# A change to a kernel

A Trainium2 kernel in raw Bass. Each change is traced through the code before it is run; then its result is given, and at the end why.

## The inputs

From the reference program:

~~~python
kernel_name = 'mk_sandwich_d1_jaxref_r8_2ba04a'
_drawn_inputs = setup_inputs
def setup_inputs(seed: int=0):
    np.random.seed(seed)
    _w = jnp.asarray
    def _L0_attn_setup():
        import jax, jax.numpy as jnp
        import numpy as np
        DIM = 512
        N_HEADS = 32
        N_KV_HEADS = 8
        HEAD_DIM = DIM // N_HEADS
        N_REP = N_HEADS // N_KV_HEADS
        THETA = 10000.0
        B, S = (4, 128)
        def _rope_cos_sin(seq_len):
            freqs = 1.0 / THETA ** (jnp.arange(0, HEAD_DIM, 2, dtype=jnp.float32) / HEAD_DIM)
            t = jnp.arange(seq_len, dtype=jnp.float32)
            ang = jnp.outer(t, freqs)
            return (jnp.cos(ang), jnp.sin(ang))
        def _apply_rope(x, cos, sin):
            xr = x[..., 0::2]
            xi = x[..., 1::2]
            c = cos[None, :, None, :]
            s = sin[None, :, None, :]
            out_r = xr * c - xi * s
            out_i = xr * s + xi * c
            return jnp.stack([out_r, out_i], axis=-1).reshape(x.shape)
        key = jax.random.key(seed)
        ks = jax.random.split(key, 5)
        sc = 1.0 / np.sqrt(DIM).astype(np.float32)
        x = jax.random.normal(ks[0], (B, S, DIM), jnp.float32)
        wq = jax.random.normal(ks[1], (DIM, N_HEADS * HEAD_DIM), jnp.float32) * sc
        wk = jax.random.normal(ks[2], (DIM, N_KV_HEADS * HEAD_DIM), jnp.float32) * sc
        wv = jax.random.normal(ks[3], (DIM, N_KV_HEADS * HEAD_DIM), jnp.float32) * sc
        wo = jax.random.normal(ks[4], (N_HEADS * HEAD_DIM, DIM), jnp.float32) * sc
        return {'x': x, 'wq': wq, 'wk': wk, 'wv': wv, 'wo': wo}
    _L0_attn_in = _L0_attn_setup()
    def _L0_ffn_setup():
        import jax, jax.numpy as jnp
        import numpy as np
        BATCH, TOK, DIM, OUT = (4, 256, 512, 512)
        E, R, TOP_K = (8, 16, 2)
        SCALING = 16.0 / R
        key = jax.random.key(seed)
        ks = jax.random.split(key, 6)
        return {'x': jax.random.normal(ks[0], (BATCH, TOK, DIM), dtype=jnp.float32), 'W_base': jax.random.normal(ks[1], (OUT, DIM), dtype=jnp.float32) / np.sqrt(DIM), 'b_base': jax.random.normal(ks[2], (OUT,), dtype=jnp.float32) * 0.01, 'W_gate': jax.random.normal(ks[3], (E, DIM), dtype=jnp.float32) * 0.01, 'A': jax.random.normal(ks[4], (E, R, DIM), dtype=jnp.float32) / np.sqrt(DIM), 'B': jax.random.normal(ks[5], (OUT, OUT // OUT * R * 0 + R), dtype=jnp.float32)[None].repeat(E, 0) * 0.0 + jax.random.normal(ks[5], (E, OUT, R), dtype=jnp.float32) * 0.02}
    _L0_ffn_in = _L0_ffn_setup()
    _d = {'L0_attn_x': _L0_attn_in['x'], 'L0_attn_wq': _L0_attn_in['wq'], 'L0_attn_wk': _L0_attn_in['wk'], 'L0_attn_wv': _L0_attn_in['wv'], 'L0_attn_wo': _L0_attn_in['wo'], 'L0_ffn_W_base': _L0_ffn_in['W_base'], 'L0_ffn_b_base': _L0_ffn_in['b_base'], 'L0_ffn_W_gate': _L0_ffn_in['W_gate'], 'L0_ffn_A': _L0_ffn_in['A'], 'L0_ffn_B': _L0_ffn_in['B']}
    _x0 = _d['L0_attn_x']
    _d['L0_attn_x'] = jax.random.normal(jax.random.fold_in(jax.random.key(seed), 1), (4, 256, 512), dtype=_x0.dtype)
    del _x0
    return _d
def setup_inputs(seed=0):
    import zlib
    import numpy as np
    out = dict(_drawn_inputs(seed))
    spreads = {}
    factors = {'L0_ffn_b_base': 8.0}
    for name, (base, spread) in spreads.items():
        noise = np.random.default_rng([zlib.crc32(name.encode()), seed]).standard_normal(out[name].shape)
        drawn = base * np.exp(spread * noise) if base else spread * noise
        out[name] = jnp.asarray(drawn.astype(out[name].dtype))
    for name, factor in factors.items():
        out[name] = (out[name] * factor).astype(out[name].dtype)
    return out
~~~

## The kernel

This version passes the check below. Parts that the changes do not touch are left out, as marked.

~~~python
from contextlib import ExitStack
import numpy as np
import concourse.bass as bass
from concourse import mybir
F32 = mybir.dt.float32
F32R = mybir.dt.float32r
BF16 = mybir.dt.bfloat16
U32 = mybir.dt.uint32
ALU = mybir.AluOpType
ACT = mybir.ActivationFunctionType
AX = mybir.AxisListType
P = 128
BATCH, SEQ, DIM = 4, 256, 512
HEADS, KV_HEADS, HEAD_DIM = 32, 8, 16
REP = HEADS // KV_HEADS
FREQS = HEAD_DIM // 2
EXPERTS, RANK = 8, 16
EPS = 1e-5
TOKENS = BATCH * SEQ
TILES = TOKENS // P
KC = DIM // P
HALF = TOKENS // 2
GROUP_KV = 4
GROUP_HEADS = GROUP_KV * REP
GROUPS = BATCH * KV_HEADS // GROUP_KV
UNITS = BATCH * KV_HEADS
PARTS = 3
MAX_PARTS = 2
RUNS = ((0, 3), (3, 2), (5, 1))
TERMS = 6
SROWS = TERMS * HEAD_DIM
TROWS = SROWS + MAX_PARTS
RING = 4
PRING = 8
ST_LAG = 9
MAX_LAG = 6
PV_LAG = 14
STEPS = 4 * (GROUPS - 1) + PV_LAG + 3
VECTOR_OUT = 5
EARLY = {UNITS + ST_LAG - 1: 0, STEPS - 2: 1}
EARLY_OUT = {UNITS + 1: 0, UNITS + ST_LAG - 1: 1}
# ... lines 42 to 44 left out
SPLIT_WEIGHTS = {15 + j: j for j in range(8)}
CAT = DIM + EXPERTS * RANK + EXPERTS
CATH = CAT // 2
YB = DIM - CATH
MASKED = -(2.0 ** 127)
def build(nc, x, wq, wk, wv, wo, wcat, lora_b, bias, tables, ident, maskq, iota, out):
    ctx = ExitStack()
    with ctx:
        place = {}
        def sb(name, shape, dt=F32):
            place[name] = nc.sbuf_base
            return ctx.enter_context(nc.sbuf_tensor(name, shape, dt))
        def over(name, shape, region, column):
            return nc.alloc_sbuf_tensor_at(name, shape, F32R, offset=place[region] + 4 * column)
        def sem(name):
            return ctx.enter_context(nc.semaphore(name))
# ... lines 61 to 123 left out
        ps = ctx.enter_context(nc.psum_tensor("ps", [P, 8, 512], F32))
        q_scr = nc.dram_tensor("q_scr", [2, SROWS, GROUP_HEADS, TOKENS], BF16, kind="Internal").ap()
        k_scr = nc.dram_tensor("k_scr", [2, SROWS, KV_HEADS, HALF], BF16, kind="Internal").ap()
        o_scr = nc.dram_tensor("o_scr", [GROUPS, P, REP * SEQ], F32, kind="Internal").ap()
        r_scr = nc.dram_tensor("r_scr", [GROUPS, 64, 64], F32, kind="Internal").ap()
# ... lines 129 to 206 left out
        SETS = [(0, 0), "K", (0, 1), (1, 0), (1, 1)]
        SET_BANKS = [(2, 3), (4, 5), (6, 7), (2, 3), (4, 5)]
        set_of = {s: i for i, s in enumerate(SETS)}
        WRITES_Q = WRITES_K = 16 * 2 * len(RUNS)
        quarters = [(w[:, j, :], h[:, j, :], l[:, j, :]) for w, h, l in ((wo_sb, wo_h, wo_l), (wcat_sb, wcat_h, wcat_l))
                    for j in range(4)]
        def wait_o(engine, count):
            late = count - 2 * VECTOR_OUT
            engine.wait_ge(o_ready[late > 0], late if late > 0 else count)
        def copy_o(engine, copy, gi, qt):
            engine.wait_ge(o_psum, 2 * gi + qt + 1)
            if gi >= 2 and qt == 0:
                engine.wait_ge(o_stored[gi % 2], 16 * (gi // 2))
            copy(o_sb[:, gi % 2, :, qt * P:(qt + 1) * P], ps[:, 6 + qt, :].rearrange("p (r n) -> p r n", r=REP))\
                .then_inc(o_ready[gi >= VECTOR_OUT], 1)
        block = ctx.enter_context(nc.Block())
        @block.sync
        def _(sp):
# ... lines 225 to 241 left out
            def write_q(i):
                half, g = SETS[i]
                dst = q_scr[g].rearrange("(s i f) h n -> i (f h) s n", s=TERMS, i=2)
                for ri in range(2):
                    if i == 4:
                        sp.wait_ge(late_low, ri + 1)
                    else:
                        sp.wait_ge(part_l[ri], i + 1)
                    sp.wait_ge(part_m, 2 * i + 1 + ri)
                    for first, count in RUNS:
                        sp.dma_start(dst[ri, :, first:first + count, half * HALF:(half + 1) * HALF],
                                     parts[:, i % 2, ri, 0:count, :]).then_inc(scr_written[i], 16)
# ... lines 254 to 264 left out
                    rows = parts[half * 64:half * 64 + 64, i % 2, ri, part:part + 1, :]
                    sp.dma_start(dst[ri, :, first:first + count, :], rows.broadcast_to([64, count, HALF]))\
                        .then_inc(k_written[half], 16)
            def wait_ring(gi):
                if gi >= RING:
                    sp.wait_ge(t_psum, 2 * GROUP_KV * (gi - RING + 1))
                elif gi >= 2:
                    sp.wait_ge(xnt_psum, TILES)
            def load_q(gi):
                b, g = divmod(gi, 2)
                sp.wait_ge(scr_written[set_of[b // 2, g]], WRITES_Q)
                wait_ring(gi)
                sp.dma_start(qst[0:SROWS, gi % RING, :, :], q_scr[g, :, :, b * SEQ:(b + 1) * SEQ])\
                    .then_inc(qk_loaded[gi % RING], 16)
            def load_k(gi):
                b, g = divmod(gi, 2)
                sp.wait_ge(k_written[b // 2], WRITES_K)
                wait_ring(gi)
                sp.dma_start(kst[0:SROWS, gi % RING, :, :],
                             k_scr[b // 2, :, g * GROUP_KV:(g + 1) * GROUP_KV, (b % 2) * SEQ:(b % 2 + 1) * SEQ])\
                    .then_inc(qk_loaded[gi % RING], 16)
            def stack_max(gi):
                sp.wait_ge(mrow_ready, gi + 1)
                for part in range(MAX_PARTS):
                    sp.dma_start(qst[SROWS + part:SROWS + part + 1, gi % RING, :, :],
                                 mrow[part * GROUP_HEADS:(part + 1) * GROUP_HEADS, gi % 2, :])\
                        .then_inc(mrow_stacked[gi % 2], 16)
            def send_out(gi):
                wait_o(sp, 2 * gi + 2)
                sp.dma_start(o_scr[gi], o_sb[:, gi % 2, :, :].rearrange("p r n -> p (r n)"))\
                    .then_inc(o_stored[gi % 2], 16)
            def fetch_out(gi):
                b, g = divmod(gi, 2)
                rows = slice(64 * g, 64 * g + 64)
                src = o_scr[gi].rearrange("(j e) n -> j e n", j=GROUP_KV)
                sp.wait_ge(o_stored[gi % 2], 16 * (gi // 2 + 1))
                if gi >= 2:
                    sp.wait_ge(rden_ready, gi - 1)
                sp.dma_start(den_pk[rows, :], src[:, HEAD_DIM, :].rearrange("j (c n) -> j c n", n=64))\
                    .then_inc(den_loaded[gi % 4], 16)
                sp.dma_start(attn_t[rows, b, :], src[:, 0:HEAD_DIM, :]).then_inc(num_loaded[gi % 4], 16)
            def store_rden(gi):
                sp.wait_ge(rden_ready, gi + 1)
                sp.dma_start(r_scr[gi], rden_pk[64 * (gi % 2):64 * (gi % 2) + 64, :]).then_inc(rden_stored[gi % 2], 16)
            def spread_rden(gi):
                b, g = divmod(gi, 2)
                sp.wait_ge(rden_stored[g], 16 * (b + 1))
                if b >= 1:
                    sp.wait_ge(attn_ready, b)
                src = r_scr[gi].rearrange("(j c) n -> j (c n)", j=GROUP_KV)
                sp.dma_start(rden_bc[64 * g:64 * g + 64, :],
                             src.unsqueeze(1).broadcast_to([GROUP_KV, HEAD_DIM, REP * SEQ])).then_inc(rden_loaded[gi % 4], 16)
            write_q(0)
            load_q(0)
            load_q(2)
            for part in range(PARTS):
                for half in range(2):
                    write_k(part, half)
            load_k(0)
            load_k(1)
            write_q(2)
            load_q(1)
            load_k(2)
            load_k(3)
            load_q(3)
            write_q(3)
            for n in range(MAX_LAG, STEPS + 5):
                for lag, count, what in ((MAX_LAG, GROUPS, stack_max), (PV_LAG + 3, GROUPS, send_out),
                                         (PV_LAG + 4, GROUPS, fetch_out), (PV_LAG + 6, GROUPS, store_rden),
                                         (PV_LAG + 7, GROUPS, spread_rden)):
                    gi, r = divmod(n - lag, 4)
                    if r == 0 and 0 <= gi < count:
                        what(gi)
                if n == WRITE_4:
                    write_q(4)
                gi, r = divmod(n - ST_LAG - 4, 4)
                if r == 0 and 0 <= gi < GROUPS - RING:
                    load_k(gi + RING)
                    load_q(gi + RING)
            for t in range(TILES):
                if t < TILES - 1:
                    sp.wait_ge(out_ready, t + 1)
                else:
                    sp.wait_ge(last_ready, 1)
                sp.dma_start(out[t * P:(t + 1) * P, :], out_sb[:, t % 2, :]).then_inc(out_stored[t % 2], 16)
            for i in range(2):
                sp.wait_ge(out_stored[i], 16 * TILES // 2)
        @block.gpsimd
        def _(pool):
            pool.memset(eps_sb[:, :], EPS).then_inc(pool_const, 1)
            pool.memset(v_aug[:, :, :, :], 0.0).then_inc(pool_const, 1)
            pool.wait_ge(pool_const, 2)
            pool.memset(v_aug[:, :, :, HEAD_DIM:HEAD_DIM + 1], 1.0).then_inc(pool_const, 1)
            pool.wait_ge(pool_const, 3)
            pool.memset(kst[SROWS:TROWS, :, :, :], 1.0).then_inc(pool_const, 1)
            pool.wait_ge(pool_const, 4)
            for i in range(len(SETS) - 1):
                a = i % 2
                pool.wait_ge(rope_mul, i + 1)
                if i >= 2:
                    pool.wait_ge(part_l[1], i - 1)
                    pool.wait_ge(part_h, 2 * (i - 2) + 2)
                pool.tensor_tensor(rot[:, a, 1, :], rope_t[:, a, 2, :], rope_t[:, a, 3, :], ALU.add).then_inc(rot_i, 1)
                pool.wait_ge(rot_i, i + 1)
                pool.wait_ge(part_h, 2 * i + 2)
                pool.tensor_tensor(resid[:, a, 1, :], rot[:, a, 1, :], parts[:, a, 1, 0, :], ALU.subtract)\
                    .then_inc(resid1[1], 1)
                pool.wait_ge(resid1[1], i + 1)
                pool.wait_ge(part_m, 2 * i + 2)
                pool.tensor_tensor(parts[:, a, 1, 2, :], resid[:, a, 1, :], parts[:, a, 1, 1, :], ALU.subtract)\
                    .then_inc(part_l[1], 1)
            def rotate_late():
                cos, sin = (tab_sb[:, j, :].unsqueeze(1).broadcast_to([P, 2, SEQ]) for j in range(2))
                re, im = (late_set[:, i, :].rearrange("p (b n) -> p b n", b=2) for i in range(2))
                pool.wait_ge(late_copied, 2)
                for j, (val, table) in enumerate(((re, cos), (im, sin), (re, sin), (im, cos))):
                    pool.tensor_tensor(late_mul[:, j, :].rearrange("p (b n) -> p b n", b=2), val, table, ALU.mult)\
                        .then_inc(late_multiplied, 1)
                for i, op in enumerate((ALU.subtract, ALU.add)):
                    pool.wait_ge(late_multiplied, 2 * i + 2)
                    pool.tensor_tensor(late_rot[:, i, :], late_mul[:, 2 * i, :], late_mul[:, 2 * i + 1, :], op)\
                        .then_inc(late_rotated, 1)
            def leave_late():
                for i in range(2):
                    pool.wait_ge(late_rotated, i + 1)
                    pool.wait_ge(part_h, 2 * 4 + 1 + i)
                    pool.tensor_tensor(late_resid[i], late_rot[:, i, :], parts[:, 0, i, 0, :], ALU.subtract)\
                        .then_inc(late_left, 1)
            def low_late():
                for i in range(2):
                    pool.wait_ge(late_left, i + 1)
                    pool.wait_ge(part_m, 2 * 4 + 1 + i)
                    pool.tensor_tensor(parts[:, 0, i, 2, :], late_resid[i], parts[:, 0, i, 1, :], ALU.subtract)\
                        .then_inc(late_low, 1)
            def divide(b):
                for g in range(2):
                    pool.wait_ge(num_loaded[(2 * b + g) % 4], 16 * (b // 2 + 1))
                    pool.wait_ge(rden_loaded[(2 * b + g) % 4], 16 * (b // 2 + 1))
                pool.tensor_tensor(attn_t[:, b, :], attn_t[:, b, :], rden_bc[:, :], ALU.mult).then_inc(attn_ready, 1)
            def attn_low_part(b):
                pool.wait_ge(attn_high, b + 1)
                pool.tensor_tensor(attn_l[:, b, :], attn_t[:, b, :], attn_h[:, b % 2, :].bitcast(F32), ALU.subtract)\
                    .then_inc(attn_low, 1)
            def residuals(s):
                t5 = s - 5
                if 0 <= t5 < TILES - 1:
                    pool.wait_ge(z2_ready, t5 + 1)
                    if t5 >= 2:
                        pool.wait_ge(out_stored[t5 % 2], 16 * (t5 // 2))
                    pool.tensor_tensor(out_sb[:, t5 % 2, :], x_sb[:, t5, :], z2[:, t5 % 2, :], ALU.add)\
                        .then_inc(out_ready, 1)
                if s < TILES:
                    pool.wait_ge(z1_ready, s + 1)
                    pool.tensor_tensor(x_sb[:, s, :], x_sb[:, s, :], z1[:, s % 2, :], ALU.add).then_inc(x1_ready, 1)
            for n in range(STEPS):
                u = n - ST_LAG
                if 0 <= u < UNITS:
                    pool.wait_ge(exp_done, 2 * u + 2)
                    blocks = probs[:, u % PRING, 0:3:2, :].rearrange("p a (r q) -> p a r q", r=REP)
                    pool.affine_select(out=blocks, in_=blocks, compare_op=ALU.is_ge, fill=0.0, base=0,
                                       pattern=[[0, 2], [0, REP], [1, P]], channel_multiplier=-1)\
                        .then_inc(probs_masked, 1)
                if n == ROTATE_4:
                    rotate_late()
                if n == SPLIT_HIGH_4:
                    leave_late()
                if n == SPLIT_MIDDLE_4:
                    low_late()
                if n in EARLY:
                    residuals(EARLY[n])
                b, r = divmod(n - PV_LAG - 12, 8)
                if r == 0 and 0 <= b < BATCH - 1:
                    divide(b)
                if r == 2 and 0 <= b < BATCH - 2:
                    attn_low_part(b)
                if n in SPLIT_WEIGHTS:
                    j = SPLIT_WEIGHTS[n]
                    pool.wait_ge(weight_high, j + 1)
                    whole, high, low = quarters[j]
                    pool.tensor_tensor(low, whole, high.bitcast(F32), ALU.subtract).then_inc(weight_low, 1)
            for s in range(2, TILES + 5):
                residuals(s)
                if s == 3:
                    divide(BATCH - 1)
                if s in (2, 4):
                    attn_low_part(BATCH - 3 + s // 2)
        @block.scalar
        def _(act):
            act.wait_ge(pool_const, 1)
            def bring_table(k, t):
                nc.scalar.activation(unused[:, k, t:t + 1], eps_sb[:, 0:1], (ACT.Exp, ACT.Sqrt)[k])
            bring_table(1, TILES)
            def sqrt(k, t):
                act.wait_ge(var_ready[k], t + 1)
                nc.scalar.activation(std[:, k, t:t + 1], mv[:, k, t, 1:2], ACT.Sqrt, bias=eps_sb[:, 0:1])\
                    .then_inc(std_ready[k], 1)
            def copy_xnt(t):
                act.wait_ge(xnt_psum, t + 1)
                nc.scalar.copy(xn_t[:, :, t * P:(t + 1) * P], ps[:, t % 2, :].rearrange("p (c n) -> p c n", c=KC))\
                    .then_inc(xnt_ready, 1)
            def split_high(i):
                a = i % 2
                for ri, ready in enumerate((rot_r, rot_i)):
                    if i == 4:
                        act.wait_ge(late_rotated, ri + 1)
                    else:
                        act.wait_ge(ready, i + 1)
                    if i >= 2:
                        if SETS[i - 2] == "K":
                            act.wait_ge(k_written[0], WRITES_K)
                            act.wait_ge(k_written[1], WRITES_K)
                        else:
                            act.wait_ge(scr_written[i - 2], WRITES_Q)
                    nc.scalar.copy(parts[:, a, ri, 0, :], (late_rot if i == 4 else rot[:, a])[:, ri, :])\
                        .then_inc(part_h, 1)
            def split_middle(i):
                a = i % 2
                for ri in range(2):
                    if i == 4:
                        act.wait_ge(late_left, ri + 1)
                    else:
                        act.wait_ge(resid1[ri], i + 1)
                    nc.scalar.copy(parts[:, a, ri, 1, :], late_resid[ri] if i == 4 else resid[:, a, ri, :])\
                        .then_inc(part_m, 1)
            def copy_v(g):
                act.wait_ge(v_psum, g + 1)
                act.wait_ge(pool_const, 3)
                for i in range(4):
                    last = nc.scalar.copy(v_aug[:, 4 * g + i, :, 0:HEAD_DIM],
                                          ps[:, 6 + g, i * P:(i + 1) * P].rearrange("p (h d) -> p h d", d=HEAD_DIM))
                last.then_inc(v_ready, 1)
            sqrt(0, 0)
            for t in range(1, 4):
                sqrt(0, t)
                copy_xnt(t - 1)
            sqrt(0, 4)
            copy_xnt(3)
# ... lines 502 to 512 left out
            def normalise(k, t, dst, src, ready):
                nc.scalar.activation(dst, src, ACT.Identity, scale=rstd[:, k, t:t + 1],
                                     bias=nmr[:, k, t:t + 1]).then_inc(ready, 1)
            def attn_high_part(b):
                act.wait_ge(attn_ready, b + 1)
                if b == 0:
                    act.wait_ge(late_rotated, 2)
                if b >= 2:
                    act.wait_ge(wo_psum, 2 * (b - 2) + 2)
                    act.wait_ge(attn_high, b)
                nc.scalar.copy(attn_h[:, b % 2, :], attn_t[:, b, :]).then_inc(attn_high, 1)
            def high_of_transpose(t):
                act.wait_ge(xn1t_psum, t + 1)
                if t >= 2:
                    act.wait_ge(cat_psum, t - 1)
                nc.scalar.copy(xn1_h[:, t % 2, :, :], ps[:, 2, :].rearrange("p (c n) -> p c n", c=KC))\
                    .then_inc(xn1_high, 1)
            def tile_step(s):
                t1, t2, t3, t4, t5 = (s - lag for lag in range(1, 6))
                if 0 <= t2 < TILES and s >= TILES:
                    high_of_transpose(t2)
                if 0 <= t3 < TILES:
                    act.wait_ge(gap_ready, t3 + 1)
                    nc.scalar.activation(gate[:, t3 % 2, 1:2], gate[:, t3 % 2, 0:1], ACT.Exp).then_inc(gexp_ready, 1)
                    bring_table(1, t3)
                if 0 <= t2 < TILES and s < TILES:
                    high_of_transpose(t2)
                if 0 <= t5 < TILES - 1:
                    act.wait_ge(scaled[3], t5 + 1)
                    if t5 >= 2:
                        act.wait_ge(out_ready, t5 - 1)
                    normalise(3, t5, z2[:, t5 % 2, :], y_sb[:, t5 % 2, :], z2_ready)
                if 0 <= t1 < TILES:
                    sqrt(2, t1)
                if s < TILES:
                    sqrt(1, s)
                    act.wait_ge(scaled[1], s + 1)
                    if s >= 2:
                        act.wait_ge(x1_ready, s - 1)
                    normalise(1, s, z1[:, s % 2, :], ps[:, (s + 1) % 2, :], z1_ready)
                if 0 <= t3 < TILES:
                    act.wait_ge(hwt_psum, t3 + 1)
                    if t3 >= 2:
                        act.wait_ge(y_psum, t3 - 1)
                    nc.scalar.copy(hw_t[:, t3 % 2, :], ps[:, 3, 0:P]).then_inc(hwt_ready, 1)
                if 0 <= t4 < TILES:
                    sqrt(3, t4)
                if 0 <= t2 < TILES:
                    bring_table(0, t2)
            for n in range(STEPS):
                u = n - ST_LAG
                if 0 <= u < UNITS:
                    act.wait_ge(t_psum, 2 * u + 1)
                    if u == 0:
                        act.wait_ge(proj_psum, len(SETS))
                        act.wait_ge(v_psum, 2)
                    if u == 2:
                        act.wait_ge(rot_r, 4)
                        act.wait_ge(rot_i, 4)
                    if u == 5:
                        act.wait_ge(part_l[0], 4)
                        act.wait_ge(part_l[1], 4)
                    if u >= PRING:
                        act.wait_ge(o_psum, 2 * ((u - PRING) // 4 + 1))
                    nc.scalar.activation(probs[:, u % PRING, 0, :], ps[:, 3, :], ACT.Exp,
                                         scale=float(HEAD_DIM) ** -0.5).then_inc(exp_done, 1)
                    act.wait_ge(t_psum, 2 * u + 2)
                    nc.scalar.activation(probs[:, u % PRING, 1:3, :], ps[:, 4:6, :], ACT.Exp,
                                         scale=float(HEAD_DIM) ** -0.5).then_inc(exp_done, 1)
                gi, r = divmod(n - MAX_LAG, 4)
                if r == 0 and 0 <= gi < GROUPS:
                    act.wait_ge(mt_psum, gi + 1)
                    if gi >= 2:
                        act.wait_ge(mrow_stacked[gi % 2], 16 * MAX_PARTS * (gi // 2))
                    nc.scalar.copy(mrow[0:MAX_PARTS * GROUP_HEADS, gi % 2, :],
                                   ps[0:MAX_PARTS * GROUP_HEADS, 0, 0:P].bitcast(BF16)).then_inc(mrow_ready, 1)
                gi, r = divmod(n - PV_LAG, 4)
                if r in (0, 2) and 0 <= gi < VECTOR_OUT:
                    copy_o(act, nc.scalar.copy, gi, r // 2)
                if n in SPLIT_WEIGHTS:
                    j = SPLIT_WEIGHTS[n]
                    if j == 0:
                        act.wait_ge(late_loaded, 80)
                    if j == 4:
                        act.wait_ge(scr_written[3], WRITES_Q)
                        act.wait_ge(scr_written[4], WRITES_Q)
                    whole, high, low = quarters[j]
                    nc.scalar.copy(high, whole).then_inc(weight_high, 1)
                if n == PV_LAG + 13:
                    attn_high_part(0)
                if n == ROTATE_4:
                    act.wait_ge(proj_psum, len(SETS))
                    for i in range(2):
                        nc.scalar.copy(late_set[:, i, :], ps[:, SET_BANKS[4][i], :]).then_inc(late_copied, 1)
                if n == SPLIT_HIGH_4:
                    split_high(4)
                if n == SPLIT_MIDDLE_4:
                    split_middle(4)
                if n in EARLY:
                    tile_step(EARLY[n])
            for s in range(2, TILES + 5):
                tile_step(s)
                if s in (2, 4):
                    attn_high_part(BATCH - 3 + s // 2)
        @block.vector
        def _(dve):
            chained = [0]
            def link(*instructions):
                for ins in instructions:
                    ins.then_inc(dve_chain, 1)
                chained[0] += len(instructions)
                dve.wait_ge(dve_chain, chained[0])
            def ln_stats(k, t, src):
                link(nc.vector.bn_stats(stats[:, k, t, :], src))
                nc.vector.bn_aggr(mv[:, k, t, :], stats[:, k, t, :]).then_inc(var_ready[k], 1)
            def ln_scale(k, t):
                dve.wait_ge(std_ready[k], t + 1)
                link(nc.vector.reciprocal(rstd[:, k, t:t + 1], std[:, k, t:t + 1]))
                nc.vector.scalar_tensor_tensor(out=nmr[:, k, t:t + 1], in0=mv[:, k, t, 0:1], scalar=-1.0,
                                               in1=rstd[:, k, t:t + 1], op0=ALU.mult, op1=ALU.mult)\
                    .then_inc(scaled[k], 1)
            def ln_apply(k, t, dst, src):
                return nc.vector.tensor_scalar(dst, src, mv[:, k, t, 0:1], rstd[:, k, t:t + 1],
                                               ALU.subtract, ALU.mult)
            def input_norm(t):
                ln_scale(0, t)
                ln_apply(0, t, xn_sb[:, t, :], x_sb[:, t, :]).then_inc(xn_ready, 1)
            for t in range(TILES):
                dve.wait_ge(x_loaded[t], 16)
                ln_stats(0, t, x_sb[:, t, :])
                if t >= 1:
                    input_norm(t - 1)
            input_norm(TILES - 1)
            dve.wait_ge(ident_loaded, 16)
            dve.wait_ge(mask_loaded, 16)
            nc.vector.tensor_copy(ident_bf[:, :], ident_sb[:, :]).then_inc(bf_const, 1)
            nc.vector.tensor_copy(mask_bf[:, :, :], mask_f[:, :].unsqueeze(1).broadcast_to([P, REP, P]))\
                .then_inc(bf_const, 1)
            dve.wait_ge(tab_loaded, 16)
            def rope(i, step):
                a = i % 2
                if step == 0:
                    tab = 2 if SETS[i] == "K" else 0
                    cos, sin = (tab_sb[:, tab + j, :].unsqueeze(1).broadcast_to([P, 2, SEQ]) for j in range(2))
                    re, im = (ps[:, bank, :].rearrange("p (b n) -> p b n", b=2) for bank in SET_BANKS[i])
                    dve.wait_ge(proj_psum, i + 1)
                    if i >= 2:
                        dve.wait_ge(rot_r, i - 1)
                        dve.wait_ge(rot_i, i - 1)
                    for j, (val, table) in enumerate(((re, cos), (im, sin), (re, sin), (im, cos))):
                        last = nc.vector.tensor_tensor(rope_t[:, a, j, :].rearrange("p (b n) -> p b n", b=2), val,
                                                       table, ALU.mult)
                    last.then_inc(rope_mul, 1)
                elif step == 1:
                    dve.wait_ge(rope_mul, i + 1)
                    if i >= 2:
                        dve.wait_ge(part_l[0], i - 1)
                    nc.vector.tensor_tensor(rot[:, a, 0, :], rope_t[:, a, 0, :], rope_t[:, a, 1, :], ALU.subtract)\
                        .then_inc(rot_r, 1)
                    dve.wait_ge(part_h, 2 * i + 1)
                    nc.vector.tensor_tensor(resid[:, a, 0, :], rot[:, a, 0, :], parts[:, a, 0, 0, :], ALU.subtract)\
                        .then_inc(resid1[0], 1)
                else:
                    dve.wait_ge(resid1[0], i + 1)
                    dve.wait_ge(part_m, 2 * i + 1)
                    nc.vector.tensor_tensor(parts[:, a, 0, 2, :], resid[:, a, 0, :], parts[:, a, 0, 1, :],
                                            ALU.subtract).then_inc(part_l[0], 1)
# ... lines 680 to 682 left out
            rope(3, 0)
            def invert(gi):
                rows = slice(64 * (gi % 2), 64 * (gi % 2) + 64)
                dve.wait_ge(den_loaded[gi % 4], 16 * (gi // 4 + 1))
                if gi >= 2:
                    dve.wait_ge(rden_stored[gi % 2], 16 * (gi // 2))
                nc.vector.reciprocal(rden_pk[rows, :], den_pk[rows, :]).then_inc(rden_ready, 1)
            def gating_choice(t):
                ga = gate[:, t % 2, :]
                logits = ps[:, 5 + 2 * (t % 2), YB + EXPERTS * RANK:CATH]
                dve.wait_ge(cat_psum, t + 1)
                link(nc.vector.tensor_copy(ga[:, 48:56], logits))
                link(nc.vector.max(ga[:, 8:16], ga[:, 48:56]))
                nc.vector.tensor_tensor(ga[:, 0:1], ga[:, 9:10], ga[:, 8:9], ALU.subtract).then_inc(gap_ready, 1)
                link(nc.vector.max_index(gate_i[:, t % 2, :], ga[:, 8:16], ga[:, 48:56]))
                link(nc.vector.tensor_copy(ga[:, 16:18], gate_i[:, t % 2, 0:2]))
# ... lines 699 to 716 left out
            def add_bias(t):
                xb = 4 + 2 * (t % 2)
                dve.wait_ge(y_psum, t + 1)
                if t >= 2:
                    dve.wait_ge(z2_ready, t - 1)
                nc.vector.tensor_tensor(y_sb[:, t % 2, 0:CATH], ps[:, xb, 0:CATH], bias_sb[:, 0:CATH], ALU.add)
                nc.vector.tensor_tensor(y_sb[:, t % 2, CATH:DIM], ps[:, xb + 1, 0:YB], bias_sb[:, CATH:DIM],
                                        ALU.add).then_inc(y_ready, 1)
            def tile_step(s):
                t1, t2, t3, t4 = (s - lag for lag in range(1, 5))
                if 0 <= t3 < TILES:
                    gating_choice(t3)
                if t3 == TILES - 1:
                    gating_weights(t3)
                if 0 <= t4 < TILES:
                    add_bias(t4)
                if 0 <= t1 < TILES:
                    dve.wait_ge(x1_ready, t1 + 1)
                    ln_stats(2, t1, x_sb[:, t1, :])
                if 0 <= t3 < TILES - 1:
                    gating_weights(t3)
                if s < TILES:
                    dve.wait_ge(wo_psum, s + 1)
                    ln_stats(1, s, ps[:, (s + 1) % 2, :])
                if 0 <= t2 < TILES:
                    dve.wait_ge(xn1_high, t2 + 1)
                    if t2 >= 2:
                        dve.wait_ge(cat_psum, t2 - 1)
                    nc.vector.tensor_tensor(xn1_l[:, t2 % 2, :, :], ps[:, 2, :].rearrange("p (c n) -> p c n", c=KC),
                                            xn1_h[:, t2 % 2, :, :].bitcast(F32), ALU.subtract).then_inc(xn1_low, 1)
                if s < TILES:
                    ln_scale(1, s)
                if 0 <= t1 < TILES:
                    ln_scale(2, t1)
                    if t1 >= 2:
                        dve.wait_ge(xn1t_psum, t1 - 1)
                    ln_apply(2, t1, xn1_sb[:, t1 % 2, :], x_sb[:, t1, :]).then_inc(xn1_ready, 1)
                if 0 <= t4 < TILES:
                    dve.wait_ge(y_ready, t4 + 1)
                    ln_stats(3, t4, y_sb[:, t4 % 2, :])
                    if t4 < TILES - 1:
                        ln_scale(3, t4)
                    else:
                        dve.wait_ge(std_ready[3], TILES)
                        link(nc.vector.reciprocal(rstd[:, 3, t4:t4 + 1], std[:, 3, t4:t4 + 1]))
                        dve.wait_ge(out_ready, t4 - 1)
                        link(ln_apply(3, t4, z2[:, t4 % 2, :], y_sb[:, t4 % 2, :]))
                        dve.wait_ge(out_stored[t4 % 2], 16 * (t4 // 2))
                        nc.vector.tensor_tensor(out_sb[:, t4 % 2, :], x_sb[:, t4, :], z2[:, t4 % 2, :], ALU.add)\
                            .then_inc(last_ready, 1)
            for n in range(STEPS):
                gi, k = divmod(n, GROUP_KV)
                if n < UNITS:
                    heads = slice(k * REP, (k + 1) * REP)
                    dve.wait_ge(s0_psum, n + 1)
                    nc.vector.tensor_reduce(nmax[:, gi % 2, 0, heads], ps[:, 0, :].rearrange("p (r k) -> p r k", r=REP),
                                            AX.X, ALU.max, negate=True).then_inc(s0_free, 1)
                    dve.wait_ge(s12_psum, n + 1)
                    nc.vector.tensor_reduce(nmax[:, gi % 2, 1, heads],
                                            ps[:, 1:3, :].rearrange("p a (r k) -> p r a k", r=REP),
                                            AX.XY, ALU.max, negate=True).then_inc(s12_free, 1)
                if k == 0 and 1 <= gi <= GROUPS:
                    full = nmax[:, (gi - 1) % 2, :, :]
                    high, low = (nmax_p[:, :, j, :] for j in range(MAX_PARTS))
                    dve.wait_ge(s12_free, n)
                    if gi >= 2:
                        dve.wait_ge(mt_psum, gi - 1)
                    link(nc.vector.tensor_copy(high, full))
                    nc.vector.tensor_tensor(low, full, high, ALU.subtract).then_inc(nmax_split, 1)
                if n in ROPE_3:
                    rope(3, ROPE_3[n])
                if n == PV_LAG + 21:
                    dve.wait_ge(attn_ready, 2)
                    dve.wait_ge(attn_high, 1)
                    nc.vector.tensor_copy(attn_h[:, 1, :], attn_t[:, 1, :]).then_inc(attn_high, 1)
                gi, r = divmod(n - PV_LAG, 4)
                if r in (0, 2) and VECTOR_OUT <= gi < GROUPS:
                    copy_o(dve, nc.vector.tensor_copy, gi, r // 2)
                gi, r = divmod(n - PV_LAG - 6, 4)
                if r == 0 and 0 <= gi < GROUPS - 1:
                    invert(gi)
                if n in EARLY:
                    tile_step(EARLY[n])
            dve.wait_ge(late_loaded, 80)
            for s in range(2, TILES + 4):
                tile_step(s)
                if s == 2:
                    invert(GROUPS - 1)
        @block.tensor
        def _(pe):
            pe.wait_ge(ident_loaded, 16)
            def turn_x(t):
                pe.wait_ge(xn_ready, t + 1)
                if t >= 2:
                    pe.wait_ge(xnt_ready, t - 1)
                for c in range(KC):
                    last = nc.tensor.transpose(ps[:, t % 2, c * P:(c + 1) * P], xn_sb[:, t, c * P:(c + 1) * P],
                                               ident_sb[:, :])
                last.then_inc(xnt_psum, 1)
            def project(i, first=0, count=2 * KC):
                if i >= 3:
                    pe.wait_ge(rope_mul, i - 2)
                if SETS[i] == "K":
                    pe.wait_ge(wk_loaded, 16)
                    pe.wait_ge(xnt_ready, TILES)
                    for ri in range(2):
                        for c in range(KC):
                            for half in range(2):
                                last = nc.tensor.matmul(ps[64 * half:64 * half + 64, SET_BANKS[i][ri], :],
                                                        wk_sb[:, c, 64 * ri:64 * ri + 64],
                                                        xn_t[:, c, half * HALF:(half + 1) * HALF],
                                                        start=(c == 0), stop=(c == KC - 1))
                else:
                    half, g = SETS[i]
                    pe.wait_ge(wq_loaded[g], 16)
                    if i == 2:
                        pe.wait_ge(v_ready, 2)
                    pe.wait_ge(xnt_ready, 4 * half + 4)
                    for m in range(first, first + count):
                        ri, c = divmod(m, KC)
                        col = (2 * g + ri) * P
                        last = nc.tensor.matmul(ps[:, SET_BANKS[i][ri], :], wq_sb[:, c, col:col + P],
                                                xn_t[:, c, half * HALF:(half + 1) * HALF],
                                                start=(c == 0), stop=(c == KC - 1))
                if first + count == 2 * KC:
                    last.then_inc(proj_psum, 1)
            def project_v(t):
                pe.wait_ge(wv_loaded, 16)
                pe.wait_ge(xnt_ready, t + 1)
                for c in range(KC):
                    last = nc.tensor.matmul(ps[:, 6 + t // 4, (t % 4) * P:(t % 4 + 1) * P],
                                            xn_t[:, c, t * P:(t + 1) * P], wv_sb[:, c, :],
                                            start=(c == 0), stop=(c == KC - 1))
                if t % 4 == 3:
                    last.then_inc(v_psum, 1)
            def turn_and_project_v(first):
                for t in range(first, first + 4):
                    turn_x(t)
                    if t > first:
                        project_v(t - 1)
                project_v(first + 3)
            turn_and_project_v(0)
            project(0)
            turn_and_project_v(4)
            for i in range(1, 4):
                project(i)
            project(4, 0, 2 * KC - sum(MATMULS_4))
            def scores(n):
                gi, k = divmod(n, GROUP_KV)
                slot = gi % RING
                if k == 0:
                    pe.wait_ge(qk_loaded[slot], 32 * (gi // RING + 1))
                if n == 0:
                    pe.wait_ge(bf_const, 2)
# ... lines 871 to 873 left out
                else:
                    pe.wait_ge(s0_free, n)
                gj, r = divmod(n - MAX_LAG - 1, 4)
                if r == 0 and 0 <= gj < GROUPS:
                    pe.wait_ge(mrow_ready, gj + 1)
                nc.tensor.matmul(ps[:, 0, :], ident_bf[:, :], mask_bf[:, :, :].rearrange("p r k -> p (r k)"),
# ... lines 880 to 886 left out
            def scores_more(n):
                gi, k = divmod(n, GROUP_KV)
                slot = gi % RING
                if n >= 1:
# ... lines 891 to 900 left out
            def turn_max(gi, n):
                pe.wait_ge(nmax_split, gi + 1)
                pe.wait_ge(s0_free, min(n + 1, UNITS))
                for qt in range(2):
                    last = nc.tensor.transpose(ps[0:MAX_PARTS * GROUP_HEADS, 0, qt * 64:(qt + 1) * 64].bitcast(BF16),
                                               nmax_p[:, qt, :, :].rearrange("p a h -> p (a h)"), ident_bf[:, :])
                last.then_inc(mt_psum, 1)
            def scores_t(u):
                gi, k = divmod(u, GROUP_KV)
                slot = gi % RING
                if k == 0:
# ... lines 912 to 914 left out
                for j, (kt, qt) in enumerate(((0, 0), (0, 1), (1, 1))):
                    if u >= 1 and j < 2:
                        pe.wait_ge(exp_done, 2 * u - 1 + j)
                    last = nc.tensor.matmul(ps[:, 3 + j, :], kst[0:TROWS, slot, k, kt * P:(kt + 1) * P],
# ... lines 919 to 922 left out
            def attend(gi, piece):
                b, g = divmod(gi, 2)
                qt, kt = ((0, 0), (1, 0), (1, 1))[piece]
                pe.wait_ge(probs_masked, 4 * gi + 4)
                if gi >= 1 and kt == 0:
                    wait_o(pe, 2 * gi - 1 + qt)
                for j in range(GROUP_KV):
# ... lines 930 to 936 left out
            def project_out(t):
# ... lines 938 to 940 left out
                if t == 1:
                    pe.wait_ge(mrow_ready, GROUPS)
                pe.wait_ge(attn_low, t // 2 + 1)
                if t >= 2:
# ... lines 945 to 953 left out
            def turn_mid(t):
                pe.wait_ge(xn1_ready, t + 1)
                if t >= 1:
                    pe.wait_ge(xn1_low, t)
                for c in range(KC):
                    last = nc.tensor.transpose(ps[:, 2, c * P:(c + 1) * P], xn1_sb[:, t % 2, c * P:(c + 1) * P],
                                               ident_sb[:, :])
                last.then_inc(xn1t_psum, 1)
            def base_down_router(t, term):
# ... lines 963 to 969 left out
                for hf in range(2):
                    for c in range(KC):
                        last = nc.tensor.matmul(ps[:, 4 + 2 * (t % 2) + hf, 0:CATH], act_part[:, t % 2, c, :],
                                                w[:, c, hf * CATH:(hf + 1) * CATH], start=(term == 0 and c == 0),
                                                stop=(term == 2 and hf == 1 and c == KC - 1), skip_group_check=True)
                if term == 2:
                    last.then_inc(cat_psum, 1)
            def turn_hw(t):
                pe.wait_ge(hw_ready, t + 1)
                if t >= 1:
                    pe.wait_ge(hwt_ready, t)
                nc.tensor.transpose(ps[:, 3, 0:P], hw[:, t % 2, :], ident_sb[:, :]).then_inc(hwt_psum, 1)
            def up_projection(t):
                pe.wait_ge(hwt_ready, t + 1)
                nc.tensor.matmul(ps[:, 4 + 2 * (t % 2), 0:CATH], hw_t[:, t % 2, :], lora_b_sb[:, 0:CATH],
                                 start=False, stop=True, skip_group_check=True)
                nc.tensor.matmul(ps[:, 5 + 2 * (t % 2), 0:YB], hw_t[:, t % 2, :], lora_b_sb[:, CATH:DIM],
                                 start=False, stop=True, skip_group_check=True).then_inc(y_psum, 1)
            def tile_step(s):
                t2, t3 = s - 2, s - 3
                if s == 2:
                    project_out(s)
                    pe.wait_ge(exp_done, 2 * UNITS)
                    wait_o(pe, 2 * GROUPS)
                if 0 <= t2 < TILES:
                    turn_mid(t2)
                if 3 <= s < TILES:
                    project_out(s)
                if 0 <= t2 < TILES:
                    base_down_router(t2, 0)
                if 0 <= t3 < TILES:
                    turn_hw(t3)
                if 0 <= t2 < TILES:
                    base_down_router(t2, 1)
                    base_down_router(t2, 2)
                if 0 <= t3 < TILES:
                    up_projection(t3)
            for n in range(STEPS):
                if n < UNITS:
                    scores(n)
# ... lines 1010 to 1013 left out
                if n < len(MATMULS_4):
                    project(4, 2 * KC - sum(MATMULS_4[n:]), MATMULS_4[n])
                gi, r = divmod(n - MAX_LAG, 4)
                if r == 0 and 0 <= gi < GROUPS:
                    turn_max(gi, n)
                gi, r = divmod(n - PV_LAG, 4)
                if r < 3 and 0 <= gi < GROUPS:
                    attend(gi, r)
                if n in EARLY_OUT:
# ... lines 1023 to 1025 left out
def rotary_tables():
    freqs = 1.0 / np.float32(10000.0) ** (np.arange(0, HEAD_DIM, 2, dtype=np.float32) / HEAD_DIM)
    angles = (np.arange(SEQ, dtype=np.float32)[:, None] * freqs.astype(np.float32)[None]).astype(np.float32)
    rows_q = np.arange(P) // GROUP_HEADS
    rows_k = (np.arange(P) % 64) // KV_HEADS
    return np.stack([f(angles).T[rows] for rows in (rows_q, rows_k) for f in (np.cos, np.sin)], axis=1)\
        .astype(np.float32)
def kernel(L0_attn_x, L0_attn_wq, L0_attn_wk, L0_attn_wv, L0_attn_wo, L0_ffn_W_base, L0_ffn_b_base, L0_ffn_W_gate,
# ... lines 1034 to 1036 left out
    def arr(a):
        return np.asarray(a)
# ... lines 1039 to 1045 left out
    arrays = {
# ... lines 1047 to 1049 left out
        "iota": np.tile(np.arange(EXPERTS, dtype=np.float32), (P, 1)),
# ... lines 1051 to 1053 left out
    args = [nc.dram_tensor(n, a.shape, mybir.dt.from_np(a.dtype), kind="ExternalInput").ap() for n, a in arrays.items()]
    out = nc.dram_tensor("out", [TOKENS, DIM], F32, kind="ExternalOutput").ap()
# ... lines 1056 to 1059 left out
~~~

## The check

Each version is built for the chip and then run in the instruction-level simulator with its race detector on. The run must end, and the outputs must be finite and agree with the reference within bounds. A version can fail by a data race, a semaphore race, a deadlock, NaN or inf, wrong values, a read of memory that it has not written, or a refusal by the build. The simulator fills memory that was never written with NaN and refuses most reads of bytes that still belong to an earlier tile.

## Change 1, to the kernel above

~~~diff
--- before.py
+++ after.py
@@ -330,8 +330,8 @@
             write_q(3)
             for n in range(MAX_LAG, STEPS + 5):
                 for lag, count, what in ((MAX_LAG, GROUPS, stack_max), (PV_LAG + 3, GROUPS, send_out),
-                                         (PV_LAG + 4, GROUPS, fetch_out), (PV_LAG + 6, GROUPS, store_rden),
-                                         (PV_LAG + 7, GROUPS, spread_rden)):
+                                         (PV_LAG + 4, GROUPS, fetch_out), (PV_LAG + 8, GROUPS, store_rden),
+                                         (PV_LAG + 9, GROUPS, spread_rden)):
                     gi, r = divmod(n - lag, 4)
                     if r == 0 and 0 <= gi < count:
                         what(gi)
@@ -432,7 +432,7 @@
                     low_late()
                 if n in EARLY:
                     residuals(EARLY[n])
-                b, r = divmod(n - PV_LAG - 12, 8)
+                b, r = divmod(n - PV_LAG - 14, 8)
                 if r == 0 and 0 <= b < BATCH - 1:
                     divide(b)
                 if r == 2 and 0 <= b < BATCH - 2:
@@ -598,7 +598,7 @@
                         act.wait_ge(scr_written[4], WRITES_Q)
                     whole, high, low = quarters[j]
                     nc.scalar.copy(high, whole).then_inc(weight_high, 1)
-                if n == PV_LAG + 13:
+                if n == PV_LAG + 15:
                     attn_high_part(0)
                 if n == ROTATE_4:
                     act.wait_ge(proj_psum, len(SETS))
@@ -785,14 +785,14 @@
                     nc.vector.tensor_tensor(low, full, high, ALU.subtract).then_inc(nmax_split, 1)
                 if n in ROPE_3:
                     rope(3, ROPE_3[n])
-                if n == PV_LAG + 21:
+                if n == PV_LAG + 23:
                     dve.wait_ge(attn_ready, 2)
                     dve.wait_ge(attn_high, 1)
                     nc.vector.tensor_copy(attn_h[:, 1, :], attn_t[:, 1, :]).then_inc(attn_high, 1)
                 gi, r = divmod(n - PV_LAG, 4)
                 if r in (0, 2) and VECTOR_OUT <= gi < GROUPS:
                     copy_o(dve, nc.vector.tensor_copy, gi, r // 2)
-                gi, r = divmod(n - PV_LAG - 6, 4)
+                gi, r = divmod(n - PV_LAG - 8, 4)
                 if r == 0 and 0 <= gi < GROUPS - 1:
                     invert(gi)
                 if n in EARLY:
~~~

### Trace

**Step 1. The hunks in order.**
- Sync loop: the `store_rden` lag goes from `PV_LAG + 6` to `+ 8` and the `spread_rden` lag from `+ 7` to `+ 9`. These touch `r_scr`, `rden_pk`, `rden_bc`, `rden_stored` and `rden_loaded`.
- Pool: `divide(b)` and `attn_low_part(b)` move two steps later. These touch `attn_t`, `attn_l`, `attn_ready` and `attn_low`.
- Scalar: `attn_high_part(0)` goes from n = 27 to n = 29 (`attn_h`, `attn_high`).
- Vector: the copy of `attn_h[:, 1]` goes from n = 35 to n = 37.
- Vector: `invert(gi)` goes from n = 20 + 4gi to n = 22 + 4gi (`den_pk`, `rden_pk`, `rden_ready`).
- No shape, operand or name is new, and no loop bound changes.

**Step 2. Constants.** GROUPS = 32 / 4 = 8 and UNITS = 32. STEPS = 4·7 + 14 + 3 = 45, so the compute loops run n = 0..44. The sync loop is `range(MAX_LAG, STEPS + 5)`, which is n = 6..49.

**Step 3. First trip, group 0.** `fetch_out(0)` is issued at n = 18. `invert(0)` stands at vector n = 22 and waits `den_loaded[0]` ≥ 16. At sync n = 22, `fetch_out(1)` comes before `store_rden(0)`, which waits `rden_ready` ≥ 1. `spread_rden(0)` follows at 23. Could this block sync before a load that the tensor queue needs? `load_q(6)` is at sync n = 21 and `load_q(7)` at 25. Their first uses are scores n = 24 and 28. What sync waits for at 22 comes from vector step 22, which precedes both uses, so no cycle forms here.

**Step 4. Middle trip, batches 0 and 1.** `divide(0)` at pool n = 28 needs `spread_rden(1)`, issued at sync n = 27 after `invert(1)` at vector n = 26. `attn_high_part(0)` at scalar n = 29 waits `attn_ready` ≥ 1, and `attn_low_part(0)` runs at pool n = 30. `EARLY_OUT` puts `project_out(0)` at n = 33, with `attn_low` ≥ 1 already due. `divide(1)` is at 36, the vector copy at 37 and `attn_low_part(1)` at 38. Part of `project_out` is left out, but its printed `attn_low` wait can be met for t = 0..3.

**Step 5. Is reuse of the reciprocal buffers still guarded?** `invert(gi)` waits `rden_stored[gi % 2]` ≥ 16·(gi // 2), so the store of gi − 2 has read the rows. `fetch_out(gi)` waits `rden_ready` ≥ gi − 1, so `invert(gi - 2)` has read `den_pk`. `spread_rden` waits `attn_ready` ≥ b before overwriting `rden_bc`. These are completion semaphores, as the Trainium skill on DMA requires for a dependent transfer. The moves open no race.

**Step 6. Last trip on the pool.** `divide(2)` falls at n = 28 + 16 = 44, the last step of the loop, so it still runs. It needs the spread of group 5, at sync n = 43, and `invert(5)` at vector n = 42. Both exist.

**Step 7. Last trips on the vector queue.** `invert(6)` would fall at n = 22 + 24 = 46, but the loop ends at 44. Before the change it fell exactly on 44. After the loop only `invert(GROUPS - 1)` runs, at s = 2. So `invert(6)` is never emitted, and `rden_ready` ends at 7 rather than 8.

**Step 8. Does that stop sync at once?** `fetch_out(7)` at n = 46 waits `rden_ready` ≥ 6, met by inverts 0..5. `store_rden(6)`, also at n = 46, waits ≥ 7. `invert(7)` can supply that: it needs `den_loaded[3]` ≥ 32, filled by groups 3 and 7, and `rden_stored[1]` ≥ 48, filled by groups 1, 3 and 5. Sync therefore goes on, but rows 0..63 of `rden_pk` still hold group 4's reciprocals. Stale, finite numbers reach group 6 through `spread_rden(6)` at n = 47.

**Step 9. Last trips on the sync queue.** `store_rden(7)` would fall at n = 22 + 28 = 50 and `spread_rden(7)` at 51. The loop ends at 49 and no call after it repeats them. `rden_loaded[3]` is incremented only for groups 3 and 7, so it stops at 16.

**Step 10. Who waits for it?** At s = 3 the pool calls `divide(BATCH - 1)`. For g = 1 it waits `rden_loaded[(2*b + g) % 4]`, index 3, for 16·(3 // 2 + 1) = 32. The value stays at 16. `attn_ready` never reaches 4, so scalar's `attn_high_part(3)` at s = 4 stalls, and pool residuals past s = 3 never run. Sync then waits for ever on `out_ready`.

**Step 11. Weighing.** Two calls fall off the sync loop and one off the vector loop. The missing `invert(6)` alone would give wrong values, but outputs are compared only once the run ends. The missing spread of group 7 leaves a wait that no increment can satisfy on any schedule. The forecast is a hang at the pool's last `divide`.

Verdict before the run: it deadlocks (chance of passing: 2 in 100).

### Result

The version deadlocked.

~~~text
DeadlockException: Deadlock detected!
simulate(): machine quiescent with 20 timeline(s) still parked — deadlock:
  core 0 I-1501: parked on SemWait { wait: SyncWait { sync_type: semaphore, id: 201, ant_name: Some("x1_ready"), wait_mode: sem_ge_imm, wait_value: Some(5), wait_reg: None }, receive_overhead_ns: 7 }
  core 0 I-292: parked on SemWait { wait: SyncWait { sync_type: semaphore, id: 215, ant_name: Some("out_ready"), wait_mode: sem_ge_imm, wait_value: Some(1), wait_reg: None }, receive_overhead_ns: 0 }
  core 0 I-3033: parked on SemWait { wait: SyncWait { sync_type: semaphore, id: 204, ant_name: Some("xn1_high"), wait_mode: sem_ge_imm, wait_value: Some(4), wait_reg: None }, receive_overhead_ns: 12 }
  core 0 I-488: parked on SemWait { wait: SyncWait { sync_type: semaphore, id: 193, ant_name: Some("rden_loaded3"), wait_mode: sem_ge_imm, wait_value: Some(32), wait_reg: None }, receive_overhead_ns: 35 }
[cut]
~~~

## Trying a fix

Steps 9 and 10 found this fault: I-488 is the pool's wait for `rden_loaded3` at 32, and `spread_rden(7)` is never emitted. The repair must let sync reach n = 51, where that call stands, and supply step 7's lost `invert(6)` before `invert(7)`, keeping the later lags.

~~~diff
--- before.py
+++ after.py
@@ -329,5 +329,5 @@
             load_q(3)
             write_q(3)
-            for n in range(MAX_LAG, STEPS + 5):
+            for n in range(MAX_LAG, STEPS + 7):
                 for lag, count, what in ((MAX_LAG, GROUPS, stack_max), (PV_LAG + 3, GROUPS, send_out),
                                          (PV_LAG + 4, GROUPS, fetch_out), (PV_LAG + 8, GROUPS, store_rden),
@@ -802,4 +802,5 @@
                 tile_step(s)
                 if s == 2:
+                    invert(GROUPS - 2)
                     invert(GROUPS - 1)
         @block.tensor
~~~

Sync now emits `store_rden(7)` at 50 and `spread_rden(7)` at 51, and no other call gains a trip. `invert(6)` needs `fetch_out(6)` and `store_rden(4)`, at sync 42 and 38. The new risk is a cycle: `invert(6)` follows the vector's `tile_step(2)`, whose printed needs rest on `attn_low` 2 and on copies already made, not on group 6. Left-out lines of `project_out` and overlaid buffers leave a small doubt. Chance of passing: 93 in 100.

The patched version passed the check.

The run confirms that both repairs together let the run end with outputs within bounds; neither hunk was tried alone, and the patched version was not run on a chip. The patch cures the fault and keeps every later lag. It puts `invert(6)` behind vector's `tile_step(2)`. Just before `dve.wait_ge(late_loaded, 80)` is another place for it, which was not tried. The forecast's words "not on group 6" hold only for group 6's reciprocals: `wait_o(pe, 2 * GROUPS)`, which stands before `turn_mid(0)`, also counts group 6's copies, made by vector n = 40. The forecast left a doubt over left-out lines of `project_out`.

## Why change 1 failed

The rule comes from the code: a threshold must not exceed the sum of the increments actually emitted. Before the change, `spread_rden(7)` fell exactly on sync's last step, 49, and `invert(6)` exactly on vector's last, 44, so both loops just reached their last calls.

The second fault breaks the same rule once the first is mended. With `range(MAX_LAG, STEPS + 7)` alone, the emitted `store_rden(7)` waits `rden_ready` ≥ 8, while without `invert(6)` only 7 increments are emitted. The added `invert(GROUPS - 2)` supplies the eighth and puts group 6's reciprocals in place of group 4's.

A chip would hang too, since the transfer is absent from its instruction stream and the Trainium skill on debugging hangs lists unsatisfiable waits as a cause.

The trace in hindsight. The forecast was right. Steps 9 and 10 decided it. One sentence of step 11 is false: the missing `invert(6)` alone would not give wrong values but would also hang, since an emitted `store_rden(7)` waits `rden_ready` ≥ 8 and the count ends at 7.

The result settles the hang and the blocked `divide`. The second fault, `invert(6)` lost at n = 46 against a loop ending at 44, does not show in the messages: the stale values of step 8 are never compared, and the `store_rden(7)` that would miss an eighth `rden_ready` is not emitted. The patched version does not have it, since it calls `invert(GROUPS - 2)` at s = 2. Step 4's `project_out` timing leaned partly on left-out lines, but the verdict did not.

To carry over. When a stage's lag grows in a software-pipelined loop, compute the step of its last group on every queue and compare it with that loop's bound or its tail calls. Then sum the increments actually emitted against the largest wait.
